# A change to a kernel

A Trainium2 kernel in raw Bass. Each change is traced through the code before it is run; then its result is given, and at the end why.

## The inputs

The reference program's inputs, by name, type and shape:

~~~text
x: float32 [8, 56, 128]
ctx_512: float32 [8, 1500, 64]
L0_attn_Wq: float32 [128, 128]
L0_attn_bq: float32 [128]
L0_attn_Wk: float32 [128, 128]
L0_attn_bk: float32 [128]
L0_attn_Wv: float32 [128, 128]
L0_attn_bv: float32 [128]
L0_attn_Wo: float32 [128, 128]
L0_attn_bo: float32 [128]
L0_xattn_ln1_g: float32 [128]
L0_xattn_ln1_b: float32 [128]
L0_xattn_ln2_g: float32 [128]
L0_xattn_ln2_b: float32 [128]
L0_xattn_a1_wq: float32 [16, 128, 32]
L0_xattn_a1_wk: float32 [16, 128, 32]
L0_xattn_a1_wv: float32 [16, 128, 32]
L0_xattn_a1_li1_w: float32 [512, 128]
L0_xattn_a1_li1_b: float32 [128]
L0_xattn_a1_lnx_g: float32 [128]
L0_xattn_a1_lnx_b: float32 [128]
L0_xattn_a1_lny_g: float32 [128]
L0_xattn_a1_lny_b: float32 [128]
L0_xattn_a1_ln3_g: float32 [128]
L0_xattn_a1_ln3_b: float32 [128]
L0_xattn_a1_li2_w: float32 [128, 512]
L0_xattn_a1_li2_b: float32 [512]
L0_xattn_a1_li3_w: float32 [512, 128]
L0_xattn_a1_li3_b: float32 [128]
L0_xattn_a2_wq: float32 [16, 128, 32]
L0_xattn_a2_wk: float32 [16, 64, 32]
L0_xattn_a2_wv: float32 [16, 64, 32]
L0_xattn_a2_li1_w: float32 [512, 128]
L0_xattn_a2_li1_b: float32 [128]
L0_xattn_a2_lnx_g: float32 [128]
L0_xattn_a2_lnx_b: float32 [128]
L0_xattn_a2_lny_g: float32 [64]
L0_xattn_a2_lny_b: float32 [64]
L0_xattn_a2_ln3_g: float32 [128]
L0_xattn_a2_ln3_b: float32 [128]
L0_xattn_a2_li2_w: float32 [128, 512]
L0_xattn_a2_li2_b: float32 [512]
L0_xattn_a2_li3_w: float32 [512, 128]
L0_xattn_a2_li3_b: float32 [128]
L0_ffn_weight: float32 [128, 128]
L0_ffn_bias: float32 [128]
L1_attn_conv_w: float32 [128, 4]
L1_attn_gate_w: float32 [128, 128]
L1_attn_gate_b: float32 [128]
L1_attn_mlp_up_w: float32 [512, 128]
L1_attn_mlp_up_b: float32 [512]
L1_attn_mlp_down_w: float32 [128, 512]
L1_attn_mlp_down_b: float32 [128]
L1_attn_state_in_w: float32 [512, 128]
L1_attn_state_out_w: float32 [128, 512]
L1_attn_state_decay_logit: float32 [4]
L1_attn_read_bits_w: float32 [18, 128]
L1_attn_write_bits_w: float32 [18, 128]
L1_attn_qkey_w: float32 [32, 128]
L1_attn_wkey_w: float32 [32, 128]
L1_attn_value_w: float32 [32, 128]
L1_attn_mem_out_w: float32 [128, 32]
L1_attn_write_gate_w: float32 [1, 128]
L1_attn_write_gate_b: float32 [1]
L1_attn_gate_long_w: float32 [1, 128]
L1_attn_gate_long_b: float32 [1]
L1_attn_gate_mem_w: float32 [1, 128]
L1_attn_gate_mem_b: float32 [1]
L1_xattn_Wq: float32 [128, 128]
L1_xattn_bq: float32 [128]
L1_xattn_Wk: float32 [64, 128]
L1_xattn_bk: float32 [128]
L1_xattn_Wv: float32 [64, 128]
L1_xattn_bv: float32 [128]
L1_xattn_Wo: float32 [128, 128]
L1_xattn_bo: float32 [128]
L1_ffn_gate_weight: float32 [8, 128]
L1_ffn_w_gate: float32 [8, 64, 128]
L1_ffn_w_up: float32 [8, 64, 128]
L1_ffn_w_down: float32 [8, 128, 64]
L1_ffn_ws_gate: float32 [128, 128]
L1_ffn_ws_up: float32 [128, 128]
L1_ffn_ws_down: float32 [128, 128]
~~~

## The kernel

This version passes the check below. Parts that the changes do not touch are left out, as marked.

~~~python
import itertools
from contextlib import ExitStack
import concourse.bass as bass
from concourse import mybir
F32 = mybir.dt.float32
BF16 = mybir.dt.bfloat16
I32 = mybir.dt.int32
ALU = mybir.AluOpType
ACT = mybir.ActivationFunctionType
X_AXIS = mybir.AxisListType.X
XY_AXES = mybir.AxisListType.XY
BATCH, SEQ, DM, CTX, CD = 8, 56, 128, 1500, 64
N = BATCH * SEQ
NP = N + 8
HEADS, TILES = 16, 4
PAIRS = BATCH // 2
CHUNKS, CP = 12, 125
ROWT = HEADS * SEQ // 128
TBLK, TB = 3, 500
HALF = N
# ... lines 21 to 28 left out
class Signal:
# ... lines 30 to 35 left out
    def count(self, product):
        return self.products.index(product) + 1
def build(nc, packs, where, ctx512, out):
    with ExitStack() as ctx:
# ... lines 40 to 57 left out
        def par(name, lo=0, hi=None, rows=128):
            p, at, n = where[name]
            return params[p][0:rows, at + lo:at + (n if hi is None else hi)]
        def col(name, j=0, rows=128):
            return par(name, j, j + 1, rows)
        psum = ctx.enter_context(nc.psum_tensor("psum", [128, 8, 512], F32))
        def bank(b, n=512, rows=128):
            return psum[0:rows, b, 0:n]
        raw = sb("raw", [CP, BATCH * CHUNKS, CD])
        normed = sb("nrm", [128, BATCH * CHUNKS, CD])
# ... lines 68 to 70 left out
        tokmem = sb("tok", [128, TOKENS, CHUNKS * 64])
        token_rows = [tokmem[:, i, :].bitcast(BF16) for i in range(TOKENS)]
        tok = [t[0:CP].rearrange("p (c d) -> p c d", d=128) for t in token_rows]
        highmem = sb("tok_high", [CP, TOKENS, CHUNKS * 65 // 2])
        tok1 = [highmem[:, i, :].bitcast(BF16).rearrange("p (c d) -> p c d", d=65) for i in range(TOKENS)]
        ident16 = sb("ident16", [128, 128], BF16)
# ... lines 77 to 79 left out
        csq = params["first"][0:CP, N:N + 24 * CD].rearrange("p (a b) -> p a b", b=CD)
# ... lines 81 to 97 left out
        def spare(lo, shape, rows=128):
            n = shape[0] * (shape[1] if len(shape) > 1 else 1)
            v = qmem[0:rows, lo:lo + n]
# ... lines 101 to 103 left out
        class Region:
            def __init__(self):
                self.at = 0
            def take(self, shape, dt=F32, rows=128):
# ... lines 108 to 111 left out
                v = scratch[0:rows, self.at:self.at + words]
# ... lines 113 to 121 left out
        R = Region()
        vS = R.take([PAIRS, 1024])
        sc = R.take([2, HEADS * SEQ])
        ex = R.take([2, HEADS * SEQ])
        pr_ = R.take([2, HEADS * 64])
# ... lines 127 to 130 left out
        R = Region()
        CR = {}
        for i in range(2):
            CR["ya", i] = R.take([CHUNKS * 128], BF16)
            CR["yb", i] = R.take([CHUNKS * 128], BF16)
        held = R.at
        for i in range(2):
            CR["qa", i] = R.take([896], BF16)
            CR["qb", i] = R.take([896], BF16)
        CR["p"] = R.take([RING, 896])
        CR["pl"] = R.take([RING, 896], BF16)
        usb = R.take([1024])
        mxp = R.take([ROWT, TBLK])
        nmx = R.take([8], BF16)
        un = kT[:, 0, 0:ROWT * CD].rearrange("p (r d) -> p r d", d=CD)
        rec = R.take([8])
        def p_high(slot):
            return CR["p"][0:CP, slot, :].bitcast(BF16).rearrange("p (n two) -> p n two", two=2)[:, :, 1]
# ... lines 149 to 152 left out
        stored = sem("stored")
        ln_cen, ln_sq, ln_var, ln_log, ln_rstd = (
            [sem(f"ln_{n}{p}") for p in range(2)] for n in ("cen", "sq", "var", "log", "rstd"))
        own_log, own_rstd = sem("own_log"), sem("own_rstd")
# ... lines 157 to 166 stand in the diff
        cx_sum, cx_cen, cx_sq, cx_var, cx_log, cx_rstd = (
            sem("ctx_" + n) for n in ("sum", "cen", "sq", "var", "log", "rstd"))
        def keep_warm(n, b=2, constant=None):
            constant = par("mean").bitcast(BF16) if constant is None else constant
            for _ in range(n):
                nc.tensor.matmul(bank(b, 256), constant[:, 0:128], constant, start=True, stop=True)
        HALVES = (slice(0, N // 2), slice(N // 2, N))
# ... lines 174 to 176 left out
        LEAD = (slice(0, 2 * SEQ), slice(2 * SEQ, N))
# ... lines 178 to 219 left out
        def sq_act(act, k, p, x=None, ready=None):
            cols = parts_of(k)[p]
            if x is None:
# ... lines 223 to 225 left out
            nc.scalar.activation(sq[:, cols], cen(k, p) if x is None else x[:, cols], ACT.Square).then_inc(ln_sq[p], 1)
# ... lines 227 to 272 left out
        def attn0_pe(pe):
# ... lines 274 to 283 left out
            for p in range(PAIRS + 1):
                if p < PAIRS:
# ... lines 286 to 301 left out
                    for h in range(HEADS):
# ... lines 303 to 310 left out
                if p:
# ... lines 312 to 315 left out
                    for h in range(HEADS):
# ... lines 317 to 379 left out
        def context_center(pool, g):
# ... lines 381 to 384 left out
            nc.gpsimd.tensor_tensor(nrm[:, crows(g), :], raw[:, crows(g), :], bc(csum[:, crows(g)], CD),
                                    ALU.subtract).then_inc(cx_cen, 1)
# ... lines 387 to 409 left out
        def self_pe(pe):
# ... lines 411 to 431 left out
            def scores(p):
# ... lines 433 to 537 left out
        def self_pool(pool):
            pool.wait_ge(loaded["third"], 16 * PIECES)
            pool.wait_ge(loaded["second"], 16)
            for p in pairs:
# ... lines 542 to 544 left out
                nc.gpsimd.tensor_tensor(
                    sc[:, p % 2, :].rearrange("p (x t) -> p x t", t=56),
                    ex[:, p % 2, :].rearrange("p (x t) -> p x t", t=56),
                    par("future").unsqueeze(1).to_broadcast([128, 16, 56]), ALU.mult).then_inc(*a1_pool.done(f"m{p}"))
# ... lines 549 to 615 left out
        class Mlp:
# ... lines 617 to 693 left out
            def residual_dve(self, dve, w, p, outer_of=None):
# ... lines 695 to 699 left out
                if outer_of is not None:
# ... lines 701 to 768 left out
        FRONT = [("Q", 0), ("Q", 1)] + [("M", u) for u in range(21)] + [("A", 0), ("A", 1)]
        LAG = 2
        SIDE = (0, 1, 7)
        def placement(front, outputs):
            at = [[] for _ in range(CHUNKS)]
# ... lines 774 to 784 left out
        class Cross:
            def __init__(self, tag, src, wk, wv):
                self.tag, self.src, self.wk, self.wv = tag, src, wk, wv
                (self.aux_ready, self.aux_freed, self.act_freed, self.scores, self.probs, self.pv_done, self.mean_turned, self.tok_high,
                 self.tok_set, self.tok1_set, self.ya_in, self.yb_in, self.q_high, self.max_set, self.rec_set, self.mean_set, self.low_dve,
                 self.low_pool, self.front_act, self.front_dve, self.front_low) = (
                    sem(f"{tag}_{n}") for n in (
                        "aux_ready", "aux_freed", "act_freed", "scores", "probs", "pv", "mean_turned", "tok_high", "tok_set", "tok1_set",
                        "ya_in", "yb_in", "q_high", "max_set", "rec_set", "mean_set", "low_dve", "low_pool",
                        "front_act", "front_dve", "front_low"))
# ... lines 795 to 797 left out
                for b in range(BATCH):
# ... lines 799 to 807 left out
                self.last = [(u, len(self.order) + k, BATCH - 1)
                             for k, u in enumerate([("N", 0), ("O", 0)])]
                self.order += [(u, b) for u, _, b in self.last]
            def plan(self):
                return FRONT, (1, 2, CHUNKS - 1)
            def place(self, b):
                return placement(b < BATCH - 1, b > 0)
            def owner(self, kind, b, c):
                return b - 1 if kind in "NO" else b + 1
            def low_on_pool(self, n):
                if n >= CHUNKS * (BATCH - 1) + 3:
                    return n % 2 == 0
                return n % CHUNKS not in self.low_dve_at
            def slot(self, h):
                return slot_of(h)
            def units_of(self, b, c):
                units = list(itertools.chain(*self.steps[b][c]))
                if c in (1, 2):
                    return [u for u in itertools.chain(*self.steps[b][1]) if u[0] == ("Q", c - 1)]
# ... lines 827 to 829 left out
            def freed(self, idx):
                return sum(u[0] not in "TN" and not self.on_act(u) and (u[0], b) != ("Q", 0) for u, b in self.order[:idx + 1])
            def freed_by_act(self, idx):
                return sum(u[0] != "N" and self.on_act(u) for u, b in self.order[:idx + 1])
            def home(self, idx):
                kind, k = self.order[idx][0]
                if idx >= len(self.front):
                    return SIDE[idx % 3]
                return (5, 0)[k] if kind == "Q" else (4, 5, 0)[(idx - 2) % 3]
            def wait_freed(self, eng, idx):
                u, b = self.order[idx]
                if u[0] == "N":
                    eng.wait_ge(self.mean_turned, 2 * b + 2)
                elif self.on_act(u):
                    eng.wait_ge(self.act_freed, self.freed_by_act(idx))
                else:
                    eng.wait_ge(self.aux_freed, self.freed(idx))
            def index(self, kind, k, b):
                return self.order.index(((kind, k), b))
            def pe_unit(self, pe, u, idx, b):
# ... lines 850 to 852 left out
                if kind == "Q" and k:
# ... lines 854 to 856 left out
                elif idx in (3, 4):
                    pe.wait_ge(self.front_low, idx - 2)
                B, i = self.home(idx), b % 2
                if kind == "Q":
                    if b:
                        self.wait_freed(pe, idx - 2)
                    for n in range(8):
                        for half in range(2):
                            j, r = n // 2, 2 * half + n % 2
                            rows = slice(64 * half, 64 * half + 64)
                            h = 4 * j + r
                            mm = nc.tensor.matmul(psum[0:65, self.home(idx + half), 56 * n:56 * n + 56],
                                                  par(self.wk, 65 * h, 65 * h + 65)[rows, :],
                                                  qT[rows, j, 56 * b:56 * b + 56], start=True, stop=True)
# ... lines 871 to 873 left out
                elif kind == "M":
                    if k == 0:
                        pe.wait_ge(self.ya_in, 16 * (b + 1))
                        if b:
                            pe.wait_ge(self.q_high, 2 * b)
# ... lines 879 to 895 stand in the diff
                        pair = un[:, 2 * q:min(2 * q + 2, ROWT), :].rearrange("p r d -> p (r d)")
                        mm = nc.tensor.transpose(psum[0:64 if q == 3 else 128, B, 128 * q:128 * q + 128], pair,
                                                 par("ident"))
                else:
                    pe.wait_ge(self.mean_turned, 2 * b + 2)
                    for h in range(HEADS):
                        j, r = h // 4, h % 4
                        mm = nc.tensor.matmul(psum[32 * r:32 * r + 32, B, 56 * j:56 * j + 56],
# ... lines 904 to 911 left out
            def pv(self, pe, n, half):
                b, c = n // CHUNKS, n % CHUNKS
                t, t1 = tok[b % TOKENS], tok1[b % TOKENS]
                sums = 6
                if half == 0:
                    pe.wait_ge(self.probs, n + 1)
# ... lines 918 to 922 left out
                    for r in range(ROWT):
                        rows = high[:, 128 * r:128 * r + 128]
                        nc.tensor.matmul(psum[:, sums, 65 * r:65 * r + 65], rows, t1[:, c, :],
                                         start=(c == 0 and r == 0), stop=False, skip_group_check=True)
                        nc.tensor.matmul(psum[:, sums, 65 * r:65 * r + 64], rows, t[:, c, 0:64],
                                         start=False, stop=False, skip_group_check=True)
                else:
                    self.wait_low(pe, n)
                    for r in range(ROWT):
                        mm = nc.tensor.matmul(psum[:, sums, 65 * r:65 * r + 65],
                                              CR["pl"][0:CP, n % RING, 128 * r:128 * r + 128], t1[:, c, :],
                                              start=False, stop=(c == CHUNKS - 1), skip_group_check=True)
# ... lines 935 to 958 stand in the diff
                    b, c = n // CHUNKS, n % CHUNKS
                    lots = list(self.steps[b][c])
                    def sums_of_earlier():
                        for half in range(2):
                            if lots:
                                for unit in lots.pop(0):
                                    self.pe_unit(pe, *unit)
                            if n >= LAG:
                                self.pv(pe, n - LAG, half)
                    if n == 0:
# ... lines 969 to 980 stand in the diff
                        self.pe_unit(pe, *unit)
                for n in range(CHUNKS * BATCH - LAG, CHUNKS * BATCH):
                    for half in range(2):
                        self.pv(pe, n, half)
                if projection is not None:
                    done = self.index("O", 0, BATCH - 2)
                    pe.wait_ge(self.probs, CHUNKS * BATCH)
                    projection(0, [HALVES[0]], self.act_freed, self.freed_by_act(done))
                    projection(1, [slice(N // 2, N - SEQ)], self.act_freed, self.freed_by_act(done))
                if projection is None:
                    pe.wait_ge(self.probs, CHUNKS * BATCH)
# ... lines 992 to 995 left out
                for unit in self.last:
                    keep_warm(4, 2 if projection is None else 4)
                    self.pe_unit(pe, *unit)
                if projection is None:
                    keep_warm(WARM_G, 2)
            def act_unit(self, act, u, idx, b):
                kind, k = u
                B, i = self.home(idx), b % 2
                if kind == "Q":
                    act.wait_ge(self.aux_ready, idx + 1)
                    if k == 0 and b >= 2:
                        self.wait_freed(act, self.index("A", 1, b - 2))
                    cols = slice(HALF * k, HALF * k + HALF)
                    nc.scalar.activation(CR["qa", i][0:64, cols], bank(B, HALF, 64), ACT.Copy)
                    ins = nc.scalar.activation(CR["qa", i][64:128, cols], bank(B, HALF, 64), ACT.Copy)
# ... lines 1011 to 1025 stand in the diff
                    if b:
                        act.wait_ge(self.aux_ready, self.index("O", 0, b - 1) + 1)
                    for odd in range(2):
                        tiles = 4 - odd
                        mine = usb[0:64, :].rearrange("p (q two t) -> p q two t", two=2, t=128)[:, 0:tiles, odd, :]
                        sums = psum[64 * odd:64 * odd + 64, B, 0:128 * tiles].rearrange("p (q t) -> p q t", t=128)
                        if self is cross1:
# ... lines 1033 to 1037 left out
                else:
                    nc.scalar.activation(oT[:, :, 56 * b:56 * b + 56],
                                         psum[:, B, 0:224].rearrange("p (j t) -> p j t", t=56), ACT.Copy
                                         ).then_inc(self.act_freed, 1)
            def front_high_act(self, act):
                act.wait_ge(self.aux_ready, 1)
                nc.scalar.activation(CR["qa", 0][0:64, 0:HALF], bank(self.home(0), HALF, 64), ACT.Copy
                                     ).then_inc(self.front_act, 1)
            def high_act(self, act, b, k):
                lot = slice(6 * k, 6 * k + 6)
                act.wait_ge(self.tok_high, 2 * b + k + 1)
                act.wait_ge(tok_ones, 2 * TOKENS + 1)
                nc.scalar.activation(tok1[b % TOKENS][:, lot, 0:64], tok[b % TOKENS][:, lot, 64:128], ACT.Copy
                                     ).then_inc(self.tok1_set, 1)
            def beside_act(self, act, b, c):
                if c == 7 and 0 < b < BATCH - 1:
# ... lines 1054 to 1059 stand in the diff
                    context_square(act, 3)
                if (b, c) == (0, 9):
                    context_rstd(act, 1)
            second_high = (0, 1)
            def run_act(self, act):
                for n in range(CHUNKS * BATCH):
                    b, c = n // CHUNKS, n % CHUNKS
                    units = self.units_of(b, c)
                    act.wait_ge(self.scores, n + 1)
                    if n >= RING:
                        act.wait_ge(self.pv_done, n - RING + 1)
                    S = 2 + 2 * (n % 2)
                    nc.scalar.activation(CR["p"][0:CP, n % RING, :].rearrange("p (f n) -> p f n", f=2),
                                         psum[0:CP, S:S + 2, 0:HALF], ACT.Exp).then_inc(self.probs, 1)
# ... lines 1074 to 1080 left out
            def low_part(self, eng, ops, n, done):
                eng.wait_ge(self.probs, n + 1)
                if n >= RING:
                    eng.wait_ge(self.pv_done, n - RING + 1)
                ops.tensor_tensor(CR["pl"][0:CP, n % RING, :], CR["p"][0:CP, n % RING, :], p_high(n % RING),
                                  ALU.subtract).then_inc(done, 1)
            def dve_unit(self, dve, u, idx, b):
                kind, k = u
                B, i = self.home(idx), b % 2
# ... lines 1090 to 1097 stand in the diff
                    nc.vector.tensor_reduce(mxp[:, r, t:t + 1], bank(B, TB), X_AXIS, ALU.max).then_inc(self.aux_freed, 1)
                    if k == 20:
                        dve.wait_ge(self.aux_freed, self.freed(idx))
                        nc.vector.tensor_reduce(nmx[:, 0:ROWT], mxp[:, :, :], X_AXIS, ALU.max,
                                                negate=True).then_inc(self.max_set, 1)
            def mean(self, dve, b):
                sums = psum[:, 6, 0:65 * ROWT].rearrange("p (r d) -> p r d", d=65)
                dve.wait_ge(self.pv_done, CHUNKS * (b + 1))
                nc.vector.reciprocal(rec[:, 0:ROWT], sums[:, :, 64]).then_inc(self.rec_set, 1)
                dve.wait_ge(self.rec_set, b + 1)
                if b:
                    dve.wait_ge(self.aux_ready, self.index("N", 0, b - 1) + 1)
                nc.vector.tensor_tensor(un, sums[:, :, 0:64], bc(rec[:, 0:ROWT], 64), ALU.mult).then_inc(self.mean_set, 1)
# ... lines 1111 to 1118 stand in the diff
                                      ).then_inc(self.front_dve, 1)
                dve.wait_ge(self.front_act, 1)
                dve.wait_ge(self.front_dve, 1)
                nc.vector.tensor_copy(CR["qa", 0][64:128, 0:2 * HALF], CR["qa", 0][0:64, 0:2 * HALF]
# ... lines 1123 to 1136 left out
            def run_dve(self, dve, projected=None):
                for n in range(CHUNKS * BATCH):
                    b, c = n // CHUNKS, n % CHUNKS
# ... lines 1140 to 1151 left out
                self.mean(dve, BATCH - 1)
                if projected is not None:
                    projected()
            def scale_tokens(self, pool, b, k):
                at = slice(CHUNKS * b + 6 * k, CHUNKS * b + 6 * k + 6)
                nc.gpsimd.tensor_tensor(nrm[:, at, :], nrm[:, at, :], bc(crstd[:, at], CD), ALU.mult
                                        ).then_inc(tok_scaled, 1)
            def split_tokens(self, pool, b, k):
                i, lot = b % TOKENS, slice(6 * k, 6 * k + 6)
                at = slice(CHUNKS * b + 6 * k, CHUNKS * b + 6 * k + 6)
                src = self.src[:, at, :]
                if self is cross1:
                    self.scale_tokens(pool, b, k)
                    pool.wait_ge(tok_scaled, 2 * b + k + 1)
                nc.gpsimd.tensor_copy(tok[i][:, lot, 64:128], src).then_inc(self.tok_high, 1)
                self.low_tokens(pool, b, k)
            def high_tokens(self, act, b, k):
                at = slice(CHUNKS * b + 6 * k, CHUNKS * b + 6 * k + 6)
                act.wait_ge(self.pv_done, CHUNKS * (b - 2))
                if self is cross1:
                    act.wait_ge(tok_scaled, 2 * b + k + 1)
                nc.scalar.activation(tok[b % TOKENS][:, 6 * k:6 * k + 6, 64:128], self.src[:, at, :], ACT.Copy
                                     ).then_inc(self.tok_high, 1)
            def low_tokens(self, pool, b, k):
                i, lot = b % TOKENS, slice(6 * k, 6 * k + 6)
                pool.wait_ge(self.tok_high, 2 * b + k + 1)
                nc.gpsimd.tensor_tensor(tok[i][:, lot, 0:64], self.src[:, CHUNKS * b + 6 * k:CHUNKS * b + 6 * k + 6, :],
                                        tok[i][:, lot, 64:128], ALU.subtract).then_inc(self.tok_set, 1)
            def run_pool(self, pool):
                for n in range(CHUNKS * BATCH):
                    b, c = n // CHUNKS, n % CHUNKS
                    if self.low_on_pool(n):
                        self.low_part(pool, nc.gpsimd, n, self.low_pool)
# ... lines 1185 to 1196 stand in the diff
                    sp.wait_ge(self.scores, CHUNKS * (b - 1))
# ... lines 1198 to 1204 stand in the diff
            units_last, second_high = (), (2, 3)
            def __init__(self, tag, src, wv):
                super().__init__(tag, src, None, wv)
                self.key_high, self.q_block, self.q_max = (sem(f"{tag}_{n}") for n in ("key_high", "q_block", "q_max"))
# ... lines 1209 to 1211 left out
            def place(self, b):
                at = [[] for _ in range(CHUNKS)]
                if b < BATCH - 1:
# ... lines 1215 to 1217 left out
                    at[11] += [[], [("A", 0)], [("A", 1)]]
                for c, lots in enumerate(at):
# ... lines 1220 to 1225 left out
                    if b < BATCH - 2 and 8 <= c < 11:
# ... lines 1227 to 1232 left out
            def low_on_pool(self, n):
                if n < CHUNKS:
                    return n not in (1, 2)
                return super().low_on_pool(n)
            def tokens_pool(self, pool, b, c):
                if b == 0 and c in (1, 2):
                    self.split_tokens(pool, 2, c - 1)
                if b and c == 5:
                    for k in range(2):
                        self.low_tokens(pool, b + 2, k)
            def keys_grouped(self, b):
                return self.key_in[b % 2], 16 * 12 * (b // 2 + 1)
            def units_of(self, b, c):
                return list(itertools.chain(*self.steps[b][c]))
            def home(self, idx):
                kind, k = self.order[idx][0]
# ... lines 1249 to 1255 stand in the diff
            def plain_queries(self, i):
                return CR["qb", i]
            def keys_high(self, i):
                return CR["yb", i]
            def keys_done(self, b):
                return self.freed(self.index("K", 2, b))
            def pe_unit(self, pe, u, idx, b):
                kind, k = u
                B, i = self.home(idx), b % 2
# ... lines 1265 to 1271 left out
                if kind == "K":
# ... lines 1273 to 1275 left out
                    cols = slice(512 * k, 512 * k + 512)
                    nc.tensor.matmul(bank(B), wk16[:, 0, :], CR["ya", i][:, cols], start=True, stop=False)
                    mm = nc.tensor.matmul(bank(B), wk16[:, 1, :], CR["ya", i][:, cols], start=False, stop=True)
                else:
# ... lines 1280 to 1286 left out
                    mm = nc.tensor.matmul(bank(B, TB), self.plain_queries(i)[:, 128 * r:128 * r + 128],
# ... lines 1288 to 1292 left out
            def maxima_pe(self, pe, beside):
                for k, u in enumerate(self.front[3:]):
                    self.pe_unit(pe, u, k + 3, 0)
                    for step in beside.get(u, ()):
# ... lines 1297 to 1302 stand in the diff
                    pe.wait_ge(self.q_block, b + 1)
                    pe.wait_ge(group_ones, 2)
                for g in range(4):
# ... lines 1306 to 1312 stand in the diff
                    super().act_unit(act, u, idx, b)
                    return
                act.wait_ge(self.aux_ready, idx + 1)
                if k == 0 and b >= 2:
                    act.wait_ge(*self.keys_grouped(b - 2))
                nc.scalar.activation(self.keys_high(b % 2)[:, 512 * k:512 * k + 512], bank(self.home(idx)), ACT.Identity,
# ... lines 1319 to 1327 left out
            def beside_act(self, act, b, c):
                if b and c in (2, 4) and b < BATCH - 2:
                    self.high_tokens(act, b + 2, c // 2 - 1)
                if c in (7, 8) and b < BATCH - 2:
                    self.high_act(act, b + 2, c - 7)
                if 4 <= c < 8 and b < BATCH - 1:
                    self.blocks_act(act, b + 1, (c - 4,))
            def dve_unit(self, dve, u, idx, b):
# ... lines 1336 to 1342 left out
                cols = slice(512 * k, 512 * k + 512)
                nc.vector.scalar_tensor_tensor(key_low[:, cols], bank(self.home(idx)), col("x_bk"),
                                               self.keys_high(b % 2)[:, cols], ALU.add, ALU.subtract
                                               ).then_inc(self.aux_freed, 1)
            def plain_dve(self, dve, b):
                dve.wait_ge(q_high, 1 if b < 2 else 2)
                nc.vector.tensor_tensor(self.plain_queries(b % 2).rearrange("p (h t) -> p h t", h=HEADS),
                                        q_plain[:, 56 * b:56 * b + 56].unsqueeze(1).to_broadcast([128, HEADS, SEQ]),
                                        par("x_heads").bitcast(BF16).rearrange("p (h t) -> p h t", h=HEADS), ALU.mult
# ... lines 1352 to 1363 left out
            def beside_dve(self, dve, b, c):
                if c == 10 and b < BATCH - 2:
                    self.plain_dve(dve, b + 2)
            def turn_tokens(self, sp, b):
                sp.wait_ge(self.tok_set, 2 * b + 2)
                if b >= 2:
                    sp.wait_ge(self.key_high, 3 * (b - 1))
                sp.dma_start_transpose(chunks_of(CR["ya", b % 2]), token_rows[b % TOKENS]
                                       ).then_inc(self.turned[b % 2], 16)
            def group_keys(self, sp, b):
                sp.wait_ge(self.aux_freed, self.keys_done(b))
                if b >= 2:
                    sp.wait_ge(self.scores, CHUNKS * (b - 1))
                for g in range(4):
                    for lot, part in enumerate((self.keys_high(b % 2), key_low, self.keys_high(b % 2))):
                        sp.dma_start(grouped[b % 2][32 * lot:32 * lot + 32, g, :], part[32 * g:32 * g + 32, :]
# ... lines 1380 to 1384 left out
        q2, q3 = (sig(n + "_pe", ["qa0", "qa1"] + [f"qb{j}" for j in range(4)]) for n in ("q2", "q3"))
        q2_act, q3_act = (sig(n + "_act", ["qa"] + [f"qb{j}" for j in range(4)]) for n in ("q2", "q3"))
        mlp1, mlp2, mlp3 = FirstMlp(), Mlp("mlp2", 6), Mlp("mlp3", 10, False)
        cross1 = Cross("cross1", nrm, "a2_wk", "a2_wv")
        cross2 = KeyCross("cross2", raw, "x_wv")
        REST = (3, 1, 7, 3)
        def lead_queries_pe(pe, w, x, ready, s):
            pe.wait_ge(*ready[0])
            for j in range(4):
                mm = nc.tensor.matmul(psum[:, 4, 112 * j:112 * j + 112], par(w, 128 * j, 128 * j + 128), x[:, LEAD[0]],
                                      start=True, stop=True)
                if j % 2:
                    mm.then_inc(*s.done(f"qa{j // 2}"))
        def rest_queries_pe(pe, w, x, ready, s, done, j):
# ... lines 1399 to 1402 left out
            nc.tensor.matmul(bank(REST[j], width(LEAD[1])), par(w, 128 * j, 128 * j + 128), x[:, LEAD[1]],
                             start=True, stop=True).then_inc(*s.done(f"qb{j}"))
        def lead_queries_act(act, scale, s, done):
            act.wait_ge(s.sem, s.count("qa1"))
            nc.scalar.activation(qT[:, 0:4, LEAD[0]], bank(4, 448).rearrange("p (j t) -> p j t", t=112),
                                 ACT.Copy, scale=scale).then_inc(*done.done("qa"))
        def rest_queries_act(act, scale, s, done):
            for j in range(4):
                act.wait_ge(s.sem, s.count(f"qb{j}"))
                nc.scalar.activation(qT[:, j, LEAD[1]], bank(REST[j], width(LEAD[1])), ACT.Identity,
                                     bias=0.0, scale=scale).then_inc(*done.done(f"qb{j}"))
# ... lines 1414 to 1423 left out
        def rest_plain_pe(pe, x, ready, j):
            if j == 0:
                pe.wait_ge(*ready[1])
                pe.wait_ge(q3_act.sem, q3_act.count("qa"))
# ... lines 1428 to 1430 left out
            nc.tensor.matmul(bank(REST[j], width(LEAD[1])), par("x_wq", 128 * j, 128 * j + 128), x[:, LEAD[1]],
                             start=True, stop=True).then_inc(*q3.done(f"qb{j}"))
# ... lines 1433 to 1436 left out
        def grouped_act(act, p):
            for g in range(4):
                act.wait_ge(q3.sem, q3.count(f"qb{g}" if p else "qa1"))
                src = bank(REST[g], width(LEAD[1])) if p else psum[:, 3, 112 * g:112 * g + 112]
                ins = nc.scalar.activation(qT[:, g, LEAD[p]], src, ACT.Identity, bias=bqs[:, g:g + 1], scale=Q_SCALE)
                if p and g < 3:
                    ins.then_inc(*q3_act.done(f"qb{g}"))
# ... lines 1444 to 1447 left out
            nc.scalar.activation(q_split[0:96, :, LEAD[p]], qT[0:96, 0:4, LEAD[p]], ACT.Copy
                                 ).then_inc(*q3_act.done("qb3" if p else "qa"))
        def low_queries_pool(pool, p):
            pool.wait_ge(q3_act.sem, q3_act.count("qb3" if p else "qa"))
            nc.gpsimd.tensor_tensor(q_split[64:96, :, LEAD[p]], qT[64:96, 0:4, LEAD[p]], q_split[64:96, :, LEAD[p]],
                                    ALU.subtract).then_inc(q_low, 1)
            pool.wait_ge(q_low, p + 1)
        def key_weights_pool(pool):
            pool.wait_ge(loaded["fifth"], 16 * PIECES)
            nc.gpsimd.memset(wk16[0:64, 1, :], 0.0).then_inc(key_weights_split, 1)
            pool.wait_ge(key_weights_split, 1)
            nc.gpsimd.tensor_copy(wk16[:, 0, :], par("x_wk")).then_inc(key_weights_split, 1)
            pool.wait_ge(key_weights_split, 2)
# ... lines 1461 to 1467 stand in the diff
            for i in range(2):
                nc.gpsimd.memset(words[96:97, 3072 * i:3072 * i + 3072], ONES).then_inc(group_ones, 1)
                pool.wait_ge(group_ones, i + 1)
        fp6_pe = sig("fp6_pe", ["wt", "xt", "xq0", "xq1", "out0", "out1"])
# ... lines 1472 to 1477 left out
        def quantize(dve, src, dst, rows, blocks, room):
            t, c, y = (room[k][0:rows, 0:32 * blocks].rearrange("p (a b) -> p a b", b=32) for k in range(3))
            am, scl, inv = (am6[0:rows, k, 0:blocks] for k in range(3))
# ... lines 1481 to 1488 left out
            link(dve, nc.vector.tensor_tensor(t, y, t, ALU.subtract))
# ... lines 1490 to 1540 left out
        R = Region()
        R.at = held
        xp = R.take([BATCH, SEQ + 3])
# ... lines 1544 to 1569 left out
        R = Region()
# ... lines 1571 to 1575 left out
        def mem_pool_early(pool):
            pool.wait_ge(cross1.act_freed, cross1.total_units())
# ... lines 1578 to 1591 left out
        def mem_pe_run(pe):
# ... lines 1593 to 1604 left out
            for b, n in ((5, "a"), (6, "b"), (4, "c"), (3, "r")):
                rows = slice(64, 128) if n == "r" else slice(0, 64)
                nc.tensor.matmul(bank(b, N, 64), par("form_" + n)[rows].bitcast(BF16), bits[rows], start=True, stop=True
# ... lines 1608 to 1612 left out
            for b, l, r in ((3, fa, fb), (5, fc, fr)):
                for h in range(2):
                    for g in range(4):
                        rows, cols = slice(32 * h, 32 * h + 8), slice(112 * g, 112 * g + 112)
                        mm = nc.tensor.matmul(psum[0:112, b + h, cols], l[rows, cols], r[rows, cols],
# ... lines 1618 to 1658 left out
            for p, cols in enumerate(HALVES):
                nc.tensor.matmul(psum[:, 1 + p, cols], par("mem_out", rows=32), readT[0:32, cols], start=True, stop=True
# ... lines 1661 to 1707 left out
            pool.wait_ge(m_dve.sem, m_dve.count("par"))
# ... lines 1709 to 1762 left out
            nc.vector.scalar_tensor_tensor(flat(er), two_banks(5), 5.0, wide("earlier"), ALU.is_gt, ALU.mult
                                           ).then_inc(*m_dve.done("er"))
# ... lines 1765 to 1908 left out
        def moe_dve(dve):
            dve.wait_ge(e_act.sem, e_act.count("score"))
            other = rs[:, :, :].unsqueeze(2).to_broadcast([112, 4, 8, 8])
# ... lines 1912 to 1915 left out
            link(dve, nc.vector.tensor_tensor(ge[:, :, :], ge[:, :, :],
                                              par("lower_index", rows=112).unsqueeze(1).to_broadcast([112, 4, 64]),
# ... lines 1918 to 1951 left out
        def _(sp):
            def in_pieces(p):
                n = packs[p].shape[1]
                for k in range(PIECES):
                    cols = slice(n * k // PIECES, n * (k + 1) // PIECES)
                    sp.dma_start(params[p][:, cols], packs[p][:, cols]).then_inc(loaded[p], 16)
            for p in ("first", "second"):
                sp.dma_start(params[p][:, :], packs[p]).then_inc(loaded[p], 16)
            for g in range(PAIRS):
                dst = raw[:, crows(g), :].rearrange("p (b c) d -> p b (c d)", b=2)
                src = ctx512[2 * g:2 * g + 2].rearrange("b (p c) d -> p b (c d)", c=CHUNKS)
                if g:
                    sp.wait_ge(a0_dve.sem, a0_dve.count(f"s{g-1}"))
                for rows in (slice(0, EVEN), slice(EVEN, CP)):
                    sp.dma_start(dst[rows], src[rows]).then_inc(raw_loaded[g], 16)
            sp.wait_ge(a0_dve.sem, a0_dve.count(f"s{PAIRS-1}"))
            in_pieces("third")
            sp.wait_ge(a1_act.sem, a1_act.count(f"o{PAIRS-1}"))
            sp.wait_ge(tok_ones, 2 * TOKENS + 1)
            cross1.turn_tokens(sp, 0)
            cross1.turn_tokens(sp, 1)
            sp.wait_ge(mlp1.dve.sem, mlp1.dve.count("res1"))
            in_pieces("fourth")
            for b in range(2, BATCH):
                cross1.turn_tokens(sp, b)
            sp.wait_ge(mlp2.dve.sem, mlp2.dve.count("res1"))
            in_pieces("fifth")
            cross2.turn_tokens(sp, 0)
            cross2.turn_tokens(sp, 1)
            for b in range(BATCH):
                if b == 1:
                    cross2.turn_tokens(sp, 2)
                cross2.group_keys(sp, b)
                if 1 < b < BATCH - 1:
                    cross2.turn_tokens(sp, b + 1)
            for p, cols in enumerate(HALVES):
                sp.wait_ge(*both(ln_c, "x6")[p])
                sp.dma_start(out[:, cols], t2[:, cols]).then_inc(stored, 16)
            sp.wait_ge(stored, 32)
        @block.gpsimd
        def _(pool):
# ... lines 1993 to 1997 left out
            nc.gpsimd.tensor_copy(ident16[:, :], par("ident")).then_inc(tok_ones, 1)
# ... lines 1999 to 2006 left out
            keys = par("a2_wk").rearrange("p (h d) -> p h d", d=65)[:, :, 0:64]
            nc.gpsimd.tensor_tensor(keys, keys, par("lnyg2").unsqueeze(1).to_broadcast([128, HEADS, CD]), ALU.mult
                                    ).then_inc(key_scaled, 1)
            pool.wait_ge(key_scaled, 1)
            self_pool(pool)
            pool.wait_ge(a1_dve.sem, a1_dve.count(f"p{PAIRS-1}"))
            pool.wait_ge(cx_rstd, 1)
            for k in range(2):
                cross1.split_tokens(pool, 0, k)
# ... lines 2016 to 2021 stand in the diff
            cross1.run_pool(pool)
            group_ones_pool(pool)
            mem_pool_early(pool)
            pool.wait_ge(mlp2.dve.sem, mlp2.dve.count("xo1"))
            cross2.split_tokens(pool, 0, 0)
# ... lines 2027 to 2029 left out
            cross2.split_tokens(pool, 0, 1)
# ... lines 2031 to 2035 left out
            cross2.split_tokens(pool, 1, 0)
# ... lines 2037 to 2039 left out
            cross2.split_tokens(pool, 1, 1)
# ... lines 2041 to 2045 left out
        def _(act):
# ... lines 2047 to 2063 left out
            cross1.front_high_act(act)
            for k in range(2):
                cross1.high_act(act, 0, k)
# ... lines 2067 to 2073 left out
            for u in FRONT[-2:]:
                cross1.copy_act(act, u, cross1.index(*u, 0), 0)
            cross1.run_act(act)
# ... lines 2077 to 2101 left out
            for u in FRONT[-2:]:
                cross2.copy_act(act, u, cross2.index(*u, 0), 0)
# ... lines 2104 to 2108 left out
        def _(dve):
# ... lines 2110 to 2125 left out
            cross1.front_dve_run(dve, {
# ... lines 2127 to 2129 left out
            cross1.run_dve(dve, lambda: mlp2.first_dve(dve, "a2", xa, 0))
# ... lines 2131 to 2164 left out
        def _(pe):
# ... lines 2166 to 2184 left out
            cross1.front_pe(pe, q2_act, {
                ("Q", 1): [lambda: mlp1.large_down_pe(pe, (0, 1))], ("M", 2): [lambda: mlp1.large_down_pe(pe, (2, 3))],
# ... lines 2187 to 2189 left out
            cross1.run_pe(pe, q2_act, lambda *projected: mlp2.proj_pe(pe, "a2", *projected))
            mlp2.proj_pe(pe, "a2", 1, [slice(N - SEQ, N)], cross1.act_freed, cross1.total_units())
# ... lines 2192 to 2292 left out
def _packs(i):
# ... lines 2294 to 2297 left out
    def rows(v, n=128):
# ... lines 2299 to 2342 left out
    A = "L1_attn_"
# ... lines 2344 to 2388 left out
        at, cols = 0, []
# ... lines 2390 to 2414 left out
~~~

## The check

Each version is built for the chip and then run in the instruction-level simulator with its race detector on. The run must end, and the outputs must be finite and agree with the reference within bounds. A version can fail by a data race, a semaphore race, a deadlock, NaN or inf, wrong values, a read of memory that it has not written, or a refusal by the build. The simulator fills memory that was never written with NaN and refuses most reads of bytes that still belong to an earlier tile.

## Change 1, to the kernel above

~~~diff
--- before.py
+++ after.py
@@ -157,10 +157,19 @@
         tok_ones = sem("token_ones")
         tok_scaled = sem("token_scaled")
         y_ones = sem("y_ones")
+        ONES = 1.0 + 16256.0 / 2 ** 23
+        def fold_keys_pool(pool):
+            keys = par("a2_wk").rearrange("p (h d) -> p h d", d=65)
+            nc.gpsimd.tensor_copy(keys[:, :, 64:65], keys[:, :, 0:1]).then_inc(key_scaled, 1)
+            pool.wait_ge(key_scaled, 2)
+            nc.gpsimd.tensor_tensor(keys[:, :, 0:64], keys[:, :, 0:64], keys[:, :, 64:65].to_broadcast([128, HEADS, CD]),
+                                    ALU.subtract).then_inc(key_scaled, 1)
+            pool.wait_ge(key_scaled, 3)
         def y_ones_set(pool):
             for i in range(2):
-                nc.gpsimd.memset(CR["yb", i][64:65, :], 1.0).then_inc(y_ones, 1)
-                pool.wait_ge(y_ones, i + 1)
+                for k in range(2):
+                    nc.gpsimd.memset(CR["yb", i][64 * k:64 * k + 1, :].bitcast(F32), ONES).then_inc(y_ones, 1)
+                    pool.wait_ge(y_ones, 2 * i + k + 1)
         pads_set = sem("pads_set")
         key_scaled = sem("key_weights_scaled")
         warm_set = sem("warm_set")
@@ -879,17 +888,18 @@
                         else:
                             pe.wait_ge(self.front_dve, 2)
                         if b < 3:
-                            pe.wait_ge(y_ones, 2)
+                            pe.wait_ge(y_ones, 4)
                     r, t = k // TBLK, k % TBLK
                     mm = nc.tensor.matmul(bank(B, TB), CR["qa", i][:, 128 * r:128 * r + 128],
                                           chunks_of(CR["ya", i])[:, 4 * t:4 * t + 4, 0:CP], start=True, stop=True)
                 elif kind == "A":
                     if k == 0:
                         pe.wait_ge(self.max_set, b + 1)
-                    for r in range(4 * k, min(4 * k + 4, ROWT)):
-                        mm = nc.tensor.matmul(psum[:, B, 128 * (r % 4):128 * (r % 4) + 128],
-                                              nmx[:, r:r + 1].to_broadcast([128, 128]), ident16[:, :],
-                                              start=True, stop=True)
+                    for r in range(3 * k, 3 * k + 4):
+                        lo, hi = max(128 * r, HALF * k), min(128 * r + 128, HALF * k + HALF)
+                        mm = nc.tensor.matmul(psum[:, B, lo - HALF * k:hi - HALF * k],
+                                              nmx[:, r:r + 1].to_broadcast([128, 128]),
+                                              ident16[:, lo - 128 * r:hi - 128 * r], start=True, stop=True)
                 elif kind == "N":
                     pe.wait_ge(self.mean_set, b + 1)
                     for q in range(4):
@@ -935,24 +945,37 @@
                     mm.then_inc(self.pv_done, 1)
             def front_pe(self, pe, act_done, beside):
                 pe.wait_ge(act_done.sem, act_done.count("qa"))
-                pe.wait_ge(key_scaled, 1)
+                pe.wait_ge(key_scaled, 3)
                 for k, u in enumerate(FRONT):
                     self.pe_unit(pe, u, k, 0)
                     for step in beside.get(u, ()):
                         step()
             def scores_pe(self, pe, n):
-                b, c, i = n // CHUNKS, n % CHUNKS, n // CHUNKS % 2
-                S = 2 + 2 * (n % 2)
-                for lhs, rhs, rows in ((CR["ya", i], CR["qa", i], 128), (CR["yb", i], CR["qb", i], 65)):
-                    if c == 0 and rows != 128:
-                        self.wait_freed(pe, self.index("A", 1, b))
-                        pe.wait_ge(self.yb_in, 16 * (b + 1))
-                        pe.wait_ge(self.front_low, 2)
+                if n % 2:
+                    return
+                b, i = n // CHUNKS, n // CHUNKS % 2
+                chunk = lambda m: slice(128 * (m % CHUNKS), 128 * (m % CHUNKS) + 128)
+                if n == 0:
+                    self.wait_freed(pe, self.index("A", 1, 0))
+                for m in (n, n + 1):
+                    if m >= 2:
+                        pe.wait_ge(self.probs, m - 1)
                     for f in range(2):
-                        mm = nc.tensor.matmul(bank(S + f, HALF), lhs[0:rows, 128 * c:128 * c + 128],
-                                              rhs[0:rows, HALF * f:HALF * f + HALF],
-                                              start=(rows == 128), stop=(rows != 128), skip_group_check=True)
-                return mm
+                        nc.tensor.matmul(bank(2 + 2 * (m % 2) + f, HALF), CR["ya", i][:, chunk(m)],
+                                         CR["qa", i][:, HALF * f:HALF * f + HALF], start=True, stop=False,
+                                         skip_group_check=True)
+                if n % CHUNKS == 0:
+                    self.wait_freed(pe, self.index("A", 1, b))
+                    pe.wait_ge(self.yb_in, 32 * (b + 1))
+                    pe.wait_ge(self.front_low, 2)
+                for m in (n, n + 1):
+                    for f in range(2):
+                        rows = slice(64 * f, 64 * f + 64)
+                        mm = nc.tensor.matmul(bank(2 + 2 * (m % 2) + f, HALF), CR["yb", i][rows, chunk(m)],
+                                              CR["qb", i][rows, HALF * f:HALF * f + HALF], start=False, stop=True,
+                                              skip_group_check=True)
+                        if f:
+                            mm.then_inc(self.scores, 1)
             def run_pe(self, pe, start, projection=None):
                 pe.wait_ge(start.sem, start.count("qb3"))
                 for n in range(CHUNKS * BATCH):
@@ -969,12 +992,7 @@
                         keep_warm(8)
                     if c == 0 and b:
                         sums_of_earlier()
-                    if n >= 2:
-                        pe.wait_ge(self.probs, n - 1)
-                    if n < 2:
-                        self.wait_freed(pe, self.index("A", 1, 0))
-                    mm = self.scores_pe(pe, n)
-                    mm.then_inc(self.scores, 1)
+                    self.scores_pe(pe, n)
                     if c or not b:
                         sums_of_earlier()
                     for unit in itertools.chain(*lots):
@@ -1011,15 +1029,18 @@
                     ins.then_inc(self.q_high, 1)
                 elif self.on_act(u):
                     self.copy_act(act, u, idx, b)
-            def shift_row(self, i):
-                return CR["qb", i], 64
+            def shift_row(self, i, k):
+                return CR["qb", i], 64 * k
             def copy_act(self, act, u, idx, b):
                 kind, k = u
                 B, i = self.home(idx), b % 2
                 lo, hi = (0, 512) if k == 0 else (512, 896)
                 act.wait_ge(self.aux_ready, idx + 1)
                 if kind == "A":
-                    tile, row = self.shift_row(i)
+                    if b and self is cross1:
+                        self.wait_freed(act, self.index("Q", 1, b))
+                    lo, hi = HALF * k, HALF * k + HALF
+                    tile, row = self.shift_row(i, k)
                     nc.scalar.activation(tile[row:row + 1, lo:hi], psum[row:row + 1, B, 0:hi - lo], ACT.Copy
                                          ).then_inc(self.act_freed, 1)
                 elif kind == "N":
@@ -1054,6 +1075,8 @@
                     self.high_act(act, b + 1, 1)
                 if c == 8 and b < BATCH - 2:
                     self.high_act(act, b + 2, 0)
+                if c in (4, 5) and b < BATCH - 2:
+                    self.high_tokens(act, b + 2, c - 4)
                 if (b, c) == (1, 4):
                     decay_act(act)
                 if (b, c) == (0, 4):
@@ -1090,8 +1113,8 @@
                 if kind == "Q":
                     dve.wait_ge(self.q_high, 2 * (b - 1) + k + 1)
                     cols = slice(HALF * k, HALF * k + HALF)
-                    nc.vector.tensor_tensor(CR["qb", i][0:64, cols], bank(B, HALF, 64), CR["qa", i][0:64, cols],
-                                            ALU.subtract).then_inc(self.aux_freed, 1)
+                    nc.vector.tensor_tensor(CR["qb", i][64 * k:64 * k + 64, cols], bank(B, HALF, 64),
+                                            CR["qa", i][0:64, cols], ALU.subtract).then_inc(self.aux_freed, 1)
                 elif kind == "M":
                     dve.wait_ge(self.aux_ready, idx + 1)
                     r, t = k // TBLK, k % TBLK
@@ -1111,8 +1134,8 @@
             def front_low_dve(self, dve, k):
                 dve.wait_ge(self.front_act, 1)
                 cols = slice(HALF * k, HALF * k + HALF)
-                nc.vector.tensor_tensor(CR["qb", 0][0:64, cols], bank(self.home(k), HALF, 64), CR["qa", 0][0:64, cols],
-                                        ALU.subtract).then_inc(self.front_low, 1)
+                nc.vector.tensor_tensor(CR["qb", 0][64 * k:64 * k + 64, cols], bank(self.home(k), HALF, 64),
+                                        CR["qa", 0][0:64, cols], ALU.subtract).then_inc(self.front_low, 1)
             def front_dve_run(self, dve, beside):
                 dve.wait_ge(self.aux_ready, 2)
                 nc.vector.tensor_copy(CR["qa", 0][0:64, HALF:2 * HALF], bank(self.home(1), HALF, 64)
@@ -1185,12 +1208,14 @@
                     if b < BATCH - 2:
                         self.tokens_pool(pool, b, c)
             def tokens_pool(self, pool, b, c):
-                if c in (1, CHUNKS - 1):
-                    if b:
-                        pool.wait_ge(self.pv_done, CHUNKS * b)
+                if c == 1:
                     if b == 2:
                         pool.wait_ge(cx_rstd, 2)
-                    self.split_tokens(pool, b + 2, int(c > 1))
+                    for k in range(2):
+                        self.scale_tokens(pool, b + 2, k)
+                if c == CHUNKS - 1:
+                    for k in range(2):
+                        self.low_tokens(pool, b + 2, k)
             def turn_tokens(self, sp, b):
                 sp.wait_ge(self.tok_set, 2 * b + 2)
                 if b >= 2:
@@ -1198,7 +1223,11 @@
                 sp.dma_start_transpose(chunks_of(CR["ya", b % 2]), token_rows[b % TOKENS]
                                        ).then_inc(self.ya_in, 16)
                 sp.wait_ge(self.ya_in, 16 * (b + 1))
-                sp.dma_start(CR["yb", b % 2][0:64, :], CR["ya", b % 2][64:128, :]).then_inc(self.yb_in, 16)
+                if b:
+                    sp.wait_ge(self.yb_in, 32 * b)
+                for k in range(2):
+                    sp.dma_start(CR["yb", b % 2][64 * k + 1:64 * k + 64, :], CR["ya", b % 2][65:128, :]
+                                 ).then_inc(self.yb_in, 16)
             def total_units(self):
                 return self.freed_by_act(len(self.order) - 1)
         class KeyCross(Cross):
@@ -1249,7 +1278,7 @@
                 if idx >= len(self.front):
                     return SIDE[idx % 3]
                 return (4, 5, 6)[k] if kind == "K" else (0, 6, 4)[(idx - 3) % 3]
-            def shift_row(self, i):
+            def shift_row(self, i, k):
                 return CR["qa", i], 96
             def block_queries(self, i):
                 return CR["qa", i]
@@ -1297,6 +1326,8 @@
                         step()
             def scores_pe(self, pe, n):
                 b, c, i = n // CHUNKS, n % CHUNKS, n // CHUNKS % 2
+                if n >= 2:
+                    pe.wait_ge(self.probs, n - 1)
                 if c == 0:
                     self.wait_freed(pe, self.index("A", 1, b))
                     pe.wait_ge(*self.keys_grouped(b))
@@ -1306,7 +1337,7 @@
                     mm = nc.tensor.matmul(psum[:, 2 + 2 * (n % 2) + g // 2, 224 * (g % 2):224 * (g % 2) + 224],
                                           grouped[i][0:97, g, 128 * c:128 * c + 128],
                                           self.block_queries(i)[0:97, 224 * g:224 * g + 224], start=True, stop=True)
-                return mm
+                mm.then_inc(self.scores, 1)
             def act_unit(self, act, u, idx, b):
                 kind, k = u
                 if kind != "K":
@@ -1461,7 +1492,6 @@
             nc.gpsimd.tensor_tensor(wk16[64:128, 1, :], par("x_wk")[64:128, :], wk16[64:128, 0, :], ALU.subtract
                                     ).then_inc(key_weights_split, 1)
             pool.wait_ge(key_weights_split, 3)
-        ONES = 1.0 + 16256.0 / 2 ** 23
         def group_ones_pool(pool):
             pool.wait_ge(cross1.tok_set, 2 * BATCH)
             pool.wait_ge(cross1.low_pool, sum(cross1.low_on_pool(n) for n in range(CHUNKS * BATCH)))
@@ -2016,6 +2046,7 @@
             pool.wait_ge(cross1.tok_set, 2)
             pool.wait_ge(a1_act.sem, a1_act.count(f"o{PAIRS-1}"))
             y_ones_set(pool)
+            fold_keys_pool(pool)
             pool.wait_ge(*both(ln_b, "xn")[0])
             for k in range(2):
                 cross1.split_tokens(pool, 1, k)
~~~

### Trace

1. Hunks in order.
- `ONES` moves up. New `fold_keys_pool` edits `a2_wk`. `y_ones_set` writes rows 0 and 64 of both `yb`, giving four increments.
- M waits `y_ones` 4. A splits its columns at `HALF` = 448.
- `front_pe` waits `key_scaled` 3. `scores_pe` works in pairs with 64-row second terms, and `run_pe` loses its waits.
- `shift_row(i, k)` changes. `copy_act` gets new columns and a wait on Q1.
- ACT `high_tokens` runs at c = 4, 5. The DVE low query goes to `qb[64k:64k+64]`.
- `tokens_pool` is split into scale and low. `turn_tokens` issues two 63-row DMAs, with `yb_in` 32 per batch.
- KeyCross takes the matching signature, the probs wait and the increment. The pool block calls the fold.

2. Arithmetic of the fold. Row 0 (and row 64) of `yb` now holds ones, so the product low(q_0)·y_0 is dropped. Is that a loss? The fold copies key column 0 to column 64 and subtracts it from columns 0..63. The projected query is then q_d − q_0, and its element 0 is exactly zero. Scores change by q_0·Σy_d. Tokens are `nrm` = `raw` minus `csum`, then scaled, so the sum vanishes up to rounding, and `lnyg2` sits in the keys, not the tokens. The dropped term is zero. Output row 64 of the Q product now carries q_0, but the printed Q readers take `bank(B, HALF, 64)`, which is 64 rows.

3. Fold order. `key_scaled` goes 1 (scale), 2 (copy), 3 (subtract), and Pool waits between them. The subtract reads column 64 and writes 0..63 in place, with each element its own input. PE reads `a2_wk` after `pe.wait_ge(key_scaled, 3)`. Could that hang? Before the fold Pool waits `tok_set` 2 and `o3`, which belong to the self-attention and its own split of batch 0. The `ln_b` wait comes after the fold. No printed wait in front of the fold depends on `front_pe`.

4. Ones. 1 + 16256/2^23 has bits 0x3F803F80, which is two bf16 ones. 1536 bf16 make 768 words, and starts 0 and 64 are quadrant starts. The increments are 1, 2, 3, 4, and M waits 4. The DMAs write rows 1..63 and 65..127, disjoint from the ones. The memory was `vS` (words 0..4095; `yb` at 768 and 2304), whose use ends with `o3`. Both Pool and SP wait for it.

5. A columns. For k=0, r = 0..3 gives 0:128, 128:256, 256:384, 384:448 with `ident16[:, 0:64]` last. For k=1, r=3 gives lo 448, hi 512, output 0:64 with ident 64:128; r=4 gives 64:192; r=6 gives 320:448. All 896 are covered, each k's 448 in one bank. `copy_act` reads `0:hi-lo` = 0:448 and writes 448k. KeyCross ignores k for the row (96) and keeps the same columns.

6. Shift row against low query. ACT writes row 64k of `qb`, a row that DVE also writes. Can the two cross? For b ≥ 1 ACT executes `self.wait_freed(act, self.index("Q", 1, b))`, and DVE writes Q0 before Q1. The body of `on_act` is left out, but `dve_unit` increments `aux_freed` for Q. For b=0, PE waited `front_low` 1 and 2 at idx 3 and 4, and A comes later with `aux_ready`. Independently, A needs `max_set`, which DVE sets after the maxima. The write order is closed both ways.

7. Score operands. f=0 uses `yb[0:64]` and `qb[0:64, 0:448]`; f=1 uses rows 64:128 and columns 448:896. DVE fills exactly those blocks, with inputs from PSUM rows 0:64 and `qa[0:64]`: one PSUM and one SBUF input, so no two SBUF quadrants. Nothing reads the unwritten quarters.

8. PSUM. The pair at n=0 opens banks 2, 3, 4, 5 with 128-row matmuls, then adds f=0 to 2, f=1 to 3, f=0 to 4, f=1 to 5. The Trainium skill states that different row tiles must not write one bank at the same time, and says `first_mm` clears a whole bank. Here neighbouring row tiles always have different banks, and the full-height matmul covers both row groups. The four groups have four banks. Matmuls complete in order by the skill's tensor engine page, so the increment on f=1 covers f=0 too.

9. Pair waits. For m, `probs` ≥ m−1 means exp(m−2) has read its banks. At n=0 the A1 wait frees banks 4 and 5 of the front units before m=1. At n=12 it waits 11, then 12. Could probs 12 hang? Exp 11 needs scores 12, given by pair (10, 11), plus ACT's earlier units, whose PE parts were issued at steps up to 10, and `pv_done` 12−RING. Sums up to pv 10 are issued by then, since `sums_of_earlier` precedes the scores at c=0. At step 4, exp 3 needs scores 4 from pair (2, 3). The last pair is (94, 95), since 12 is even and no pair crosses a batch. KeyCross keeps A1 at c=0, and n=1 follows in PE order.

10. `yb_in`. SP waits `32*b` before adding batch b's two DMAs, so PE's `32*(b+1)` can be met only by both DMAs complete. Overwriting `ya`/`yb` for b ≥ 2 waits `scores` 12(b−1), which covers the last matmul on that buffer. `qb` of b is rewritten only after Q of b left PE, behind batch b−2's scores.

11. Tokens. The removed Pool wait is `pv_done` CHUNKS·b. Who now protects `tok[(b+2)%TOKENS]`? ACT's `high_tokens(b+2)` waits `CHUNKS * (b' - 2)` = 12b, the same number, and Pool's `low_tokens` waits `tok_high`, which ACT raises after that. So the low write inherits the order. `high_act(b+2, 0)` at c=8 follows on ACT with its own `tok_high` wait.

12. `tok_high` has two writers. Pool makes 1..4 (batches 0, 1), ACT 5 onward. ACT's first waits `tok_scaled` 5, issued by Pool after it passed `tok_high` 4. For batch 3, `tok_scaled` 7 comes at (1,1), after Pool's (0,11) waits of 5 and 6. No count can be borrowed.

13. Liveness there: ACT at (0,4) needs Pool's (0,1), which needs `probs` ≤ 2. At (b,4) ACT needs pv 12b−1, issued at PE step 12b+1. Pool at (b,11) needs ACT's (b,5). The `cx_rstd` 2 wait at b=2 needs ACT's (0,9). Each points backwards. Scaling at c=1 touches only `nrm`, and batches 4 and up only after that rstd.

14. Weighing. The riskiest new access is the low-token write with no `pv_done` wait of its own; `pool.wait_ge(self.tok_high, 2 * b + k + 1)` behind ACT's `pv_done` wait closes it. Next is the shared shift row, closed by the Q1 wait. The left-out bodies (`on_act`, placement) leave some residue. The forecast is a pass.

Verdict before the run: it passes the check (chance of passing: 81 in 100).

### Result

The version passed the check. It also gave the right result on a Trainium2 chip.

## Why change 1 passed

A near version failed with a data race:

~~~text
PsumBankConflict: PSUM bank conflict (core 0): Activation READ(psum) and the earlier PE WRITE(psum) both use PSUM bank 4, partitions 0-31, and nothing orders them: the earlier instruction is PE instruction #886 and engine Activation is only synchronized with PE instructions through #871.
Prior Instruction I-4878 :  PE Matmult out=[dt.float32@psum_set+2048:[[4096, 128], [1, 448]]] in=[dt.bfloat16@scratch_set+6144:[[22600, 128], [1, 448]], dt.bfloat16@scratch_set+128:[[22600, 128], [1, 128]]] start_tensor_calc=True stop_tensor_calc=False tile_size=(128, 128) tile_position=(0, 0) 
[cut]
~~~

From that version to this one:

~~~diff
--- before.py
+++ after.py
@@ -956,4 +956,6 @@
                 b, i = n // CHUNKS, n // CHUNKS % 2
                 chunk = lambda m: slice(128 * (m % CHUNKS), 128 * (m % CHUNKS) + 128)
+                if n == 0:
+                    self.wait_freed(pe, self.index("A", 1, 0))
                 for m in (n, n + 1):
                     if m >= 2:
~~~

The most breakable place is the start of cross1's score pairs. At `n == 0` the loop over `(n, n + 1)` opens banks 2, 3, 4 and 5. The front unit `("A", 0)` sits at idx 23, where `(4, 5, 0)[(idx - 2) % 3]` gives bank 4, and `("A", 1)` at idx 24 gives bank 5. ACT's `copy_act` still has to read both. The line `self.wait_freed(pe, self.index("A", 1, 0))`, placed before that loop, holds PE until both copies are done.

The near version lacks it. There the A1 wait comes only under `if n % CHUNKS == 0`, after the four opening matmuls. The message's PE write starts at element 2048, which is bank 4, 448 wide, with a weight offset of 128 (chunk 1): the m = 1, f = 0 matmul. The unordered ACT read is likely `copy_act` of A0. The message decides the rule: two engines on one bank and quadrant need an order. The Trainium skill's PSUM page agrees and describes an error on the chip; the near version's chip run is not run.

The kernel before had `if n < 2: self.wait_freed(...)` ahead of its matmuls. Later batches use `SIDE = (0, 1, 7)` for A, clear of banks 2 to 5.

The trace in hindsight. The forecast was right. Step 9 decided it: "the A1 wait frees banks 4 and 5 of the front units before m=1" names the exact line that the near version lacks, though the closing step ranked the token write as the riskiest access instead. Recounting confirms the waits 11 and 12 at n = 12, the A slices up to 320:448, and `tok_high` 1 to 4 from Pool. Steps 6, 9 and 11 rested partly on left-out lines: the body of `on_act`, the placement and `RING`, and `TOKENS`. The pass settles those doubts for this build in the simulator; the chip result was separately right.

To carry over. When score matmuls are regrouped so that several PSUM banks are opened before an existing wait, list which earlier units still have readers in each bank, and check that the wait for the last such reader stands before the first matmul into it.
